# A change to a kernel

A Trainium2 kernel in raw Bass. Each change is traced through the code before it is run; then its result is given, and at the end why.

## The inputs

From the reference program:

~~~python
kernel_name = 'mk_seq_postln_d2_jaxref_r4_3e02f0'
~~~

The reference program's inputs, by name, type and shape:

~~~text
L0_attn_sequence: float32 [1, 4096, 256]
L0_attn_A: float32 [256, 16]
L0_attn_W_B: float32 [16, 256]
L0_attn_b_B: float32 [16]
L0_attn_W_C: float32 [16, 256]
L0_attn_b_C: float32 [16]
L0_attn_W_Delta: float32 [1, 256]
L0_attn_b_Delta: float32 [1]
L0_attn_bias_Delta: float32 [1]
L0_ffn_Wr: float32 [256, 32]
L0_ffn_br: float32 [32]
L0_ffn_Wg_s: float32 [256, 128]
L0_ffn_bg_s: float32 [128]
L0_ffn_Wu_s: float32 [256, 128]
L0_ffn_bu_s: float32 [128]
L0_ffn_Wd_s: float32 [128, 256]
L0_ffn_bd_s: float32 [256]
L0_ffn_Wg: float32 [32, 256, 128]
L0_ffn_bg: float32 [32, 128]
L0_ffn_Wu: float32 [32, 256, 128]
L0_ffn_bu: float32 [32, 128]
L0_ffn_Wd: float32 [32, 128, 256]
L0_ffn_bd: float32 [32, 256]
L1_attn_in_proj_w: float32 [1024, 256]
L1_attn_conv_w: float32 [512, 4]
L1_attn_conv_b: float32 [512]
L1_attn_x_proj_w: float32 [96, 512]
L1_attn_dt_proj_w: float32 [512, 64]
L1_attn_dt_proj_b: float32 [512]
L1_attn_A_log: float32 [512, 16]
L1_attn_D_param: float32 [512]
L1_attn_out_proj_w: float32 [256, 512]
L1_ffn_Wm: float32 [256, 256]
L1_ffn_bm: float32 [256]
L1_ffn_expert_emb: float32 [32, 16]
L1_ffn_W1: float32 [16, 32, 128]
L1_ffn_b1: float32 [16, 128]
L1_ffn_W2: float32 [16, 128, 32]
L1_ffn_b2: float32 [16, 32]
L1_ffn_Wo: float32 [256, 256]
L1_ffn_bo: float32 [256]
~~~

## The kernel

This version passes the check below. Parts that the changes do not touch are left out, as marked.

~~~python
from contextlib import ExitStack
import concourse.bass as bass
from concourse import mybir
ALU = mybir.AluOpType
ACT = mybir.ActivationFunctionType
F32 = mybir.dt.float32
AX_X = mybir.AxisListType.X
P = 128
CH = 512
N_STATE = 16
DPT = P // N_STATE
QUAD = 32
# ... lines 13 to 16 left out
class Norm:
# ... lines 18 to 46 left out
    def centre(self, dve, c, bank):
# ... lines 48 to 51 left out
        for half in range(2):
            self.nc.vector.tensor_tensor(self.zc[:, half], src[:, half], bank,
                                         ALU.subtract).then_inc(self.zc_ready, 1)
# ... lines 55 to 70 left out
        at = c % (self.xT.shape[2] // CH)
# ... lines 72 to 77 left out
def layer0(nc, xT, k, wa, wb, next_weights):
# ... lines 79 to 97 left out
    with ExitStack() as ctx:
# ... lines 99 to 148 left out
        loaded = sem("loaded")
# ... lines 150 to 197 left out
        LOADS = 10 * 16
# ... lines 199 to 289 left out
        def _(pe):
# ... lines 291 to 376 left out
            def iteration(i, s):
                for n in range(STEPS):
# ... lines 379 to 384 left out
                    elif n == NT and below(i, NCH - 1):
# ... lines 386 to 392 left out
                    if n % NQ == 2 and n < NT:
                        for t in range(n - 6, n - 2):
                            if t >= 0 and below(i, NCH):
                                add_states(i, t)
                            elif t < 0 and below(i, NCH + 1) and not is_int(i, 0):
# ... lines 398 to 427 left out
            pe.wait_ge(loaded, LOADS)
# ... lines 429 to 582 left out
        def _(pool):
            def find_error(c):
                pool.wait_ge(soft, c * 5 + 4)
                nc.gpsimd.tensor_tensor(err[:], e_abs[:], err[:], ALU.subtract).then_inc(step_part, 1)
# ... lines 587 to 593 left out
            def low_a(c, m):
                pool.wait_ge(xa_high, c * 2 + m + 1)
                rows, of = slice(P // 2, P), slice(2 * m, 2 * m + 2)
                nc.gpsimd.tensor_tensor(xa[rows, of, :], raw_x[rows], xa[rows, of, :].bitcast(F32), ALU.subtract
# ... lines 598 to 604 left out
            def split_gu(n, g):
                slot = (n - OFF) % RING
                pool.wait_ge(gu_high, g + 1)
                nc.gpsimd.tensor_tensor(gu[1][:, slot, :], raw_gu[:, slot, :], gu[0][:, slot, :].bitcast(F32),
                                        ALU.subtract).then_inc(gu_low, 1)
            def split_dn(n, g):
                slot = (n - OFF) % RING
                pool.wait_ge(dn_high, g + 1)
                nc.gpsimd.tensor_tensor(dn[1][:, slot, :], raw_d[:, slot, 0:D], dn[0][:, slot, :].bitcast(F32),
                                        ALU.subtract).then_inc(dn_low, 1)
            def split_inner(e, g):
                pool.wait_ge(dn_low, g + 1)
                pool.wait_ge(in_high, g + 1)
                nc.gpsimd.tensor_tensor(parts[1][:, e % RING, :], inner[:, e % RING, :],
                                        parts[0][:, e % RING, :].bitcast(F32), ALU.subtract).then_inc(in_low, 1)
            def iteration(i, s):
                for n in range(STEPS):
# ... lines 622 to 636 left out
                    if n == Q_LOGITS + 1 and has(i, "logits"):
                        pool.wait_ge(xb_high, i)
                        nc.gpsimd.tensor_tensor(xb[1][:, 1 - s], xT[:, :, cols(i - 1)],
                                                xb[0][:, 1 - s].bitcast(F32), ALU.subtract).then_inc(xb_low, 1)
# ... lines 641 to 656 left out
        def _(dve):
# ... lines 658 to 729 left out
            def share(i):
                c = i - 1
                nc.vector.tensor_tensor(rest[:], aff[:], rest[:], ALU.subtract).then_inc(route, 1)
# ... lines 733 to 776 left out
            def centre_a(i):
                dve.wait_ge(work_ready, item(i, "mean_a") + 1)
                for half in range(2):
                    nc.vector.tensor_tensor(zc[:, half], za[:, half], work_ps[:], ALU.subtract
# ... lines 781 to 783 left out
            def centre_b(i):
# ... lines 785 to 787 left out
                for half in range(2):
                    nc.vector.tensor_tensor(zc[:, half], zb[:, half], work_ps[:], ALU.subtract
# ... lines 790 to 792 left out
            dve.wait_ge(loaded, LOADS)
# ... lines 794 to 804 left out
class ScanWeights:
    LOADS = 7 * 16
# ... lines 807 to 818 left out
        self.w, self.loaded = w, ctx.enter_context(nc.semaphore("c_loaded"))
# ... lines 820 to 822 left out
        in_w, x_w, dt_w, out_w, conv_w, vecs, a_cols, loaded = self.all
# ... lines 824 to 830 left out
def layer1_scan(nc, xT, k, w, weights):
# ... lines 832 to 845 left out
    with ExitStack() as ctx:
# ... lines 847 to 855 left out
        in_w, x_w, dt_w, out_w, conv_w, vecs, a_cols, loaded = weights.all
# ... lines 857 to 915 left out
        LOADS = ScanWeights.LOADS
# ... lines 917 to 940 left out
        def _(pe):
            def project_x(r, m):
                if m == 0:
                    if is_int(r, 1):
                        pe.wait_ge(dtp_left, NM)
                    elif not is_int(r, 0):
                        pe.wait_ge(gp_left, (r - 1) * NM)
                elif m == 1:
# ... lines 949 to 979 left out
            def project_dt(r, m):
                if m == 0:
                    pe.wait_ge(xd_left, r * 2 + 2)
                elif m == 1:
# ... lines 984 to 992 left out
            def project_gate(c, m, first, last):
# ... lines 994 to 996 left out
                elif m == 1:
# ... lines 998 to 1049 left out
            def chunk(c, s, first, last):
                r, t = c + 1, 1 - s
                for q in range(NU):
                    if q + 1 < NU:
                        spread_b(c, s, q + 1)
                    elif not last:
# ... lines 1056 to 1058 left out
                    elif q < 2 and not first:
                        add_states(c - 1, NU + q - 2)
                    if not last:
                        if q < 4:
                            project_x(r, q)
                        elif q < 12:
                            convolve(r, (q - 4) // 2, ((0, 1), (2, 3))[q % 2])
                        elif q in (14, 15):
                            project_u(r, t, ((0, 1), (2, 3))[q % 2])
                        elif 18 <= q < 22:
                            project_dt(r, q - 18)
                    if not first:
                        if q in (12, 13):
                            project_out(c - 1, 0, ((0, 1), (2, 3))[q % 2], last)
                        elif q in (16, 17):
# ... lines 1074 to 1084 left out
            pe.wait_ge(loaded, LOADS)
# ... lines 1086 to 1101 left out
        def _(act):
# ... lines 1103 to 1142 left out
            def first_exp_abs(pair):
                ms = slice(pair * PAIR, (pair + 1) * PAIR)
# ... lines 1145 to 1150 left out
            def first_log(pair):
                ms = slice(pair * PAIR, (pair + 1) * PAIR)
# ... lines 1153 to 1173 left out
            def chunk(c, s, first, last):
                r, t = c + 1, 1 - s
                for q in range(NU):
# ... lines 1177 to 1186 left out
                    elif not first:
# ... lines 1188 to 1195 left out
                    if not last:
                        if 5 <= q < 9:
                            leave_x(r, q - 5)
                        elif q in (10, 12, 14, 16):
                            leave_conv(r, t, (q - 10) // 2)
                        elif q == 17:
                            keep_halo(r)
                            activate_u(r, t)
                        elif q == 20:
                            leave_x_dbl(r, t)
                        elif 23 <= q < 27:
# ... lines 1207 to 1217 left out
            act.wait_ge(loaded, LOADS)
# ... lines 1219 to 1237 left out
        def _(pool):
            def pair_of(pair):
                return slice(pair * PAIR, (pair + 1) * PAIR)
            def low(r, s):
                pool.wait_ge(xd_left, r * 2 + 2)
                nc.gpsimd.tensor_tensor(b_parts[BLO:, s, :], x_dbl[BLO:, :], b_parts[BLO:, s, :].bitcast(F32),
                                        ALU.subtract).then_inc(b_low, 1)
                pool.wait_ge(b_low, r + 1)
            def log_error(r, s, pair):
                ms = pair_of(pair)
                pool.wait_ge(w_ready, 7 if is_int(r, 0) else r * 8 + 6)
                nc.gpsimd.tensor_tensor(dtu[:, s, ms], e[:, ms], dtu[:, s, ms], ALU.subtract).then_inc(err_ready, 1)
# ... lines 1250 to 1305 left out
        def _(dve):
# ... lines 1307 to 1325 left out
            def first_input():
                ms = slice(0, PAIR)
                dve.wait_ge(w_ready, 3)
                nc.vector.tensor_tensor(dtu[:, 0, ms], e[:, ms], dtu[:, 0, ms], ALU.subtract).then_inc(err_ready, 1)
# ... lines 1330 to 1351 left out
            def centre(c):
# ... lines 1353 to 1355 left out
                for half in range(2):
                    src = z[:, half] if c >= 0 else xT[:, half, bass.ts(NCH - 1, CH)]
                    nc.vector.tensor_tensor(zc[:, half], src, bank_b[:], ALU.subtract).then_inc(zc_ready, 1)
# ... lines 1359 to 1381 left out
            dve.wait_ge(loaded, LOADS)
# ... lines 1383 to 1391 left out
            for rows in (slice(RANK, BLO), slice(BLO, P)):
                one = k["ident"][rows, rows.start:rows.start + N_STATE]
                nc.vector.tensor_copy(sel_b[rows], one.unsqueeze(2).broadcast_to([BLO - RANK, N_STATE, P])
# ... lines 1395 to 1405 left out
def layer1_experts(nc, xT, k, w):
# ... lines 1407 to 1409 left out
    HEADS, DH, E, INNER = 8, 32, w["w1"].shape[1], w["w1"].shape[2]
    assert DH == QUAD and INNER == P and HEADS * DH == 2 * P and HEADS * E == P
    F32R = mybir.dt.float32r
    GROUPS = 2
    HPG = HEADS // GROUPS
    NU = E * GROUPS
# ... lines 1416 to 1418 left out
    HEAD0, LOGITS, TURN, BACK = GROUPS, GROUPS + HEADS, GROUPS + HEADS + 1, GROUPS + HEADS + 2
# ... lines 1420 to 1423 left out
    def small(c, u):
        if c + 1 < NCH:
            if u in U_HALF:
                yield "item", c + 1, u - U_HALF[0]
            yield from (("item", c + 1, HEAD0 + j) for j in range(HEADS) if U_HEAD[j] == u)
# ... lines 1429 to 1447 left out
    number = {use: i for i, use in enumerate(ring_uses)}
    assert len(number) == len(ring_uses)
    with ExitStack() as ctx:
# ... lines 1451 to 1458 left out
        w_dram = nc.dram_tensor("d_w_scratch", (2, GROUPS, HPG, E, CH), F32, kind="Internal").ap()
        raw = sb("raw", [P, E * INNER])
        emb_raw = sb("emb_raw", [P, E])
        w1 = sb("w1", [P, E, INNER], F32R)
        emb = sb("emb", [P, HEADS, P], F32R)
        w2 = sb("w2", [P, E, DH])
        b1 = sb("b1", [P, E])
        b2 = sb("b2", [P, E])
# ... lines 1467 to 1473 left out
        order = sb("order", [P, E])
        heads = sb("heads", [P, 2, HEADS, CH], F32R)
        logit = sb("logit", [P, CH])
        probs = sb("probs", [P, BPC * HEADS, E])
        key = sb("key", [P, BPC * HEADS, E])
        mask = sb("mask", [P, BPC * HEADS, E])
        stat = sb("stat", [P, BPC * HEADS])
# ... lines 1481 to 1486 left out
        loaded = sem("loaded")
        sel_ready = sem("sel_ready")
        split_ready = sem("split_ready")
# ... lines 1490 to 1496 left out
        emb_ready = sem("emb_ready")
# ... lines 1498 to 1509 left out
        NSPLIT = 6
# ... lines 1511 to 1513 left out
        LOADS = 8 * 16
        @block.sync
        def _(sp):
# ... lines 1517 to 1519 left out
            sp.dma_start(raw[:], w["w1"].rearrange("p e i -> p (e i)")).then_inc(loaded, 16)
            sp.dma_start(emb_raw[:], w["emb"]).then_inc(loaded, 16)
# ... lines 1522 to 1530 left out
            def spread(c, s, q):
# ... lines 1532 to 1535 left out
                src = w_dram[s, q % GROUPS, :, q // GROUPS, :].unsqueeze(1).broadcast_to([HPG, DH, CH])
# ... lines 1537 to 1553 left out
        def _(pe):
            def take(kind, c, i=0):
                at = number[kind, c, i]
                if at >= 2:
# ... lines 1558 to 1560 left out
                    elif kind == "out":
                        pe.wait_ge(norm.z_ready, c * 2 + i + 1 + norm.FREE)
                    elif kind == "mean":
                        pe.wait_ge(norm.zc_ready, c * 2 + 4)
                    elif kind == "var":
                        pe.wait_ge(norm.log_ready, c + 2)
                    elif i < HEAD0:
                        pe.wait_ge(low_ready, c * GROUPS + i + 1)
                    elif i < LOGITS:
                        pe.wait_ge(head_ready, c * HEADS + i - HEAD0 + 1)
                    elif i == LOGITS:
                        pe.wait_ge(logit_kept, c + 1)
                    elif i == TURN:
# ... lines 1574 to 1576 left out
            def product(c, s, i):
# ... lines 1578 to 1582 left out
                elif i == LOGITS:
                    pe.wait_ge(head_ready, (c + 1) * HEADS)
# ... lines 1585 to 1589 left out
                elif i < LOGITS:
                    g, j = (i - HEAD0) // HPG, (i - HEAD0) % HPG
                    for part in range(2):
                        last = nc.tensor.matmul(work_ps[:], sel[:, j, part, :], parts[:, g, part, :],
                                                start=(part == 0), stop=(part == 1))
                elif i == LOGITS:
                    for g in range(HEADS):
                        last = nc.tensor.matmul(work_ps[:], emb[:, g, :], heads[:, s, g, :],
                                                start=(g == 0), stop=(g == HEADS - 1))
                elif i == TURN:
                    pe.wait_ge(logit_kept, c + 1)
                    for b in range(BPC):
                        last = nc.tensor.transpose(work_ps[:, b * P:(b + 1) * P], logit[:, b * P:(b + 1) * P],
                                                   k["ident"])
                else:
                    pe.wait_ge(route, (c + 1) * ROUTE)
                    for b in range(BPC):
                        last = nc.tensor.transpose(
                            work_ps[:, b * P:(b + 1) * P],
                            probs[:, b * HEADS:(b + 1) * HEADS, :].rearrange("p g e -> p (g e)"), k["ident"])
                last.then_inc(work_ready, 1)
            def up(c, s, q, r):
                e, g = q // GROUPS, q % GROUPS
                if q == 0 and r == 0:
                    pe.wait_ge(head_ready, (c + 1) * HEADS)
                pe.wait_ge(gelu_ready, c * 2 * NU + 2 * q + r + 1)
                for j in range(2):
                    last = nc.tensor.matmul(up_ps[(2 * q + r + c * 2 * NU) % UP][:, j, :], w1[:, e, :], heads[:, s, g * HPG + 2 * r + j, :],
                                            start=True, stop=True)
                last.then_inc(up_ready, 1)
            def down(c, q):
                e = q // GROUPS
                take("down", c, q)
                pe.wait_ge(gelu_ready, c * 2 * NU + 2 * q + 2 + UP)
                for j in range(HPG):
                    last = nc.tensor.matmul(bank("down", c, q)[j * DH:(j + 1) * DH, :], w2[:, e, :],
                                            hmid[:, (2 * q + j // 2) % HM, j % 2, :], start=True, stop=True)
                last.then_inc(down_ready, 1)
            def project_out(c, s, half):
                take("out", c, half)
                pe.wait_ge(add_ready, (c + 1) * NADD)
                for g in range(GROUPS):
                    last = nc.tensor.matmul(bank("out", c, half)[:], out_w[:, g, half * P:(half + 1) * P], acc[:, s, g, :],
                                            start=(g == 0), stop=(g == GROUPS - 1))
                last.then_inc(out_ready, 1)
            def mean(c):
                take("mean", c)
                norm.mean(pe, c, bank("mean", c)[:])
            def variance(c):
                take("var", c)
                norm.variance(pe, c, bank("var", c)[:])
            def small_product(s, kind, c, i):
                if kind == "item":
                    product(c, s, i)
                elif kind == "out":
                    project_out(c, s, i)
                else:
                    mean(c)
            def chunk(c, s, first, last):
                for u in range(PAIRS):
                    between = list(small(c, u))
                    up(c, s, 2 * u, 0)
                    up(c, s, 2 * u, 1)
                    if len(between) >= 1:
                        small_product(1 - s, *between[0])
                    up(c, s, 2 * u + 1, 0)
                    if len(between) == 2:
                        small_product(1 - s, *between[1])
                    if u != U_OUT:
                        up(c, s, 2 * u + 1, 1)
                    for q in (2 * u - 2, 2 * u - 1):
                        if q >= 0:
                            down(c, q)
                        elif not first:
                            down(c - 1, NU + q)
                    if u == U_VAR and not first:
                        variance(c - 2)
                    if u == U_OUT:
                        up(c, s, 2 * u + 1, 1)
            pe.sem_inc(down_ready, HM // 2)
            pe.wait_ge(heads_loaded, 3 * 16)
            for i in range(ITEMS):
# ... lines 1672 to 1680 stand in the diff
            variance(NCH - 2)
            project_out(NCH - 1, 1, 0)
            project_out(NCH - 1, 1, 1)
            mean(NCH - 1)
            variance(NCH - 1)
        @block.scalar
        def _(act):
            def high(c, g):
                act.wait_ge(work_ready, c * ITEMS + g + 1)
                nc.scalar.activation(parts[:, g, 0, :], bank("item", c, g)[:], ACT.Identity, bias=heads_b[:, g:g + 1]
                                     ).then_inc(high_ready, 1)
            def keep_logits(c):
                act.wait_ge(work_ready, c * ITEMS + LOGITS + 1)
                nc.scalar.copy(logit[:], bank("item", c, LOGITS)[:]).then_inc(logit_kept, 1)
            def exp(c):
                act.wait_ge(route, c * ROUTE + 2)
                nc.scalar.activation(probs[:], probs[:], ACT.Exp).then_inc(exp_ready, 1)
            def keep_weights(c):
                act.wait_ge(work_ready, (c + 1) * ITEMS)
                act.wait_ge(w_stored, c * 16)
                nc.scalar.copy(w_t[:], bank("item", c, BACK)[:]).then_inc(wt_ready, 1)
            def chunk(c, s, first, last):
                for q in range(NU):
                    e = q // GROUPS
                    for r in range(2):
                        act.wait_ge(up_ready, c * 2 * NU + 2 * q + r + 1)
                        if r == 0:
                            act.wait_ge(down_ready, c * NU + q + 1)
                        nc.scalar.activation(hmid[:, (2 * q + r) % HM],
                                             up_ps[(2 * q + r + c * 2 * NU) % UP][:], ACT.Gelu,
                                             bias=b1[:, e:e + 1]).then_inc(gelu_ready, 1)
                        if r == 1 and not last:
                            for g in range(GROUPS):
                                if q == 2 * U_HALF[g]:
                                    high(c + 1, g)
                    if q == Q_SQUARE:
                        norm.square(act, c - 1)
                    if q == Q_EXP:
                        if not first:
                            norm.deviation(act, c - 2, bank("var", c - 2)[:])
                        if not last:
                            exp(c + 1)
                    if not last:
                        if q == 2 * U_LOGITS:
                            keep_logits(c + 1)
                        if q == 2 * U_BACK:
                            keep_weights(c + 1)
            act.wait_ge(heads_loaded, 3 * 16)
            act.sem_inc(gelu_ready, UP)
            for g in range(GROUPS):
                high(0, g)
            act.wait_ge(loaded, LOADS)
            keep_logits(0)
            exp(0)
            keep_weights(0)
            over_chunks(act, NCH, chunk)
            norm.deviation(act, NCH - 2, bank("var", NCH - 2)[:])
            norm.square(act, NCH - 1)
# ... lines 1739 to 1767 stand in the diff
                    pool.wait_ge(prod_ready, c * NU + q + 1 + EO)
                    if q >= 2 * GROUPS:
# ... lines 1770 to 1777 stand in the diff
            def low(c, g):
                dve.wait_ge(high_ready, c * GROUPS + g + 1)
                nc.vector.scalar_tensor_tensor(out=parts[:, g, 1, :], in0=bank("item", c, g)[:], scalar=heads_b[:, g:g + 1],
                                               in1=parts[:, g, 0, :].bitcast(F32),
                                               op0=ALU.add, op1=ALU.subtract).then_inc(low_ready, 1)
            def keep_head(c, s, i):
                dve.wait_ge(work_ready, c * ITEMS + HEAD0 + i + 1)
                nc.vector.tensor_copy(heads[:, s, i, :], bank("item", c, HEAD0 + i)[:]).then_inc(head_ready, 1)
            def per_head(a):
                return a.unsqueeze(2).broadcast_to([P, BPC * HEADS, E])
            def step(c, n, ins):
                ins.then_inc(route, 1)
                dve.wait_ge(route, c * ROUTE + n)
            def route_max(c):
                dve.wait_ge(work_ready, c * ITEMS + TURN + 1)
                turned = bank("item", c, TURN)[:].rearrange("p (g e) -> p g e", e=E)
                step(c, 1, nc.vector.reduce_max(stat[:], turned, axis=AX_X))
                step(c, 2, nc.vector.tensor_tensor(probs[:], turned, per_head(stat[:]), ALU.subtract))
            def route_pick(c, n):
                if n == 0:
                    dve.wait_ge(exp_ready, c + 1)
                    step(c, 3, nc.vector.reduce_sum(stat[:], probs[:], axis=AX_X))
                    step(c, 4, nc.vector.reciprocal(stat[:], stat[:]))
                elif n == 1:
                    step(c, 5, nc.vector.tensor_tensor(probs[:], probs[:], per_head(stat[:]), ALU.mult))
                elif n == 2:
                    step(c, 6, nc.vector.tensor_tensor(
                        key[:], probs[:], order[:].unsqueeze(1).broadcast_to([P, BPC * HEADS, E]), ALU.mult))
                elif n == 3:
                    step(c, 7, nc.vector.reduce_max(stat[:], key[:], axis=AX_X))
                elif n == 4:
                    step(c, 8, nc.vector.tensor_tensor(mask[:], key[:], per_head(stat[:]), ALU.is_lt))
                    step(c, 9, nc.vector.tensor_tensor(mask[:], mask[:], key[:], ALU.mult))
                elif n == 5:
                    step(c, 10, nc.vector.reduce_max(stat[:], mask[:], axis=AX_X))
                else:
                    nc.vector.tensor_tensor(mask[:], key[:], per_head(stat[:]), ALU.is_ge).then_inc(picked, 1)
                    dve.wait_ge(picked, c + 1)
                    step(c, 11, nc.vector.tensor_tensor(probs[:], probs[:], mask[:], ALU.mult))
            def weigh(c, s, q):
                e, g = q // GROUPS, q % GROUPS
                dve.wait_ge(w_loaded[q % WR], (c * (NU // WR) + q // WR + 1) * 16)
                dve.wait_ge(down_ready, c * NU + q + 1 + HM // 2)
                if q < GROUPS:
                    out = acc[:, s, g, :]
                else:
                    dve.wait_ge(add_ready, c * NADD + max(q - PR - GROUPS + 1, 0))
                    out = prod[:, q % PR, :]
                nc.vector.scalar_tensor_tensor(out=out, in0=bank("down", c, q)[:], scalar=b2[:, e:e + 1],
                                               in1=w_rep[:, q % WR, :], op0=ALU.add, op1=ALU.mult
                                               ).then_inc(prod_ready, 1)
            def residual(c, half):
                dve.wait_ge(out_ready, c * 2 + half + 1)
                norm.add_residual(dve, c, half, bank("out", c, half)[:], out_b[:, half:half + 1])
            def chunk(c, s, first, last):
                for q in range(NU + 1):
                    u = (q + 1) // 2
                    if q % 2 == 1:
                        if not last:
                            if u in U_HALF:
                                low(c + 1, u - U_HALF[0])
                            for i in range(HEADS):
                                if u == U_HEAD[i]:
                                    keep_head(c + 1, 1 - s, i)
                            if u == U_TURN:
                                route_max(c + 1)
                        if not first:
                            if u == U_OUT:
                                residual(c - 1, 0)
                                residual(c - 1, 1)
                        if u == U_MEAN:
                            norm.centre(dve, c - 1, bank("mean", c - 1)[:])
                    if q >= 1:
                        weigh(c, s, q - 1)
                    if q == Q_SCALE and not first:
                        norm.scale(dve, c - 2)
                    for n in range(PICKS):
                        if not last and q == Q_PICK + (0, 0, 0, 0, 1, 2, 2)[n]:
                            route_pick(c + 1, n)
            dve.wait_ge(heads_loaded, 3 * 16)
# ... lines 1858 to 1862 left out
            for i in range(HEADS):
                keep_head(0, 0, i)
            dve.wait_ge(emb_ready, 3 * HEADS)
# ... lines 1866 to 1882 left out
        loaded = ctx.enter_context(nc.semaphore("x_loaded"))
# ... lines 1884 to 1977 left out
~~~

## The check

Each version is built for the chip and then run in the instruction-level simulator with its race detector on. The run must end, and the outputs must be finite and agree with the reference within bounds. A version can fail by a data race, a semaphore race, a deadlock, NaN or inf, wrong values, a read of memory that it has not written, or a refusal by the build. The simulator fills memory that was never written with NaN and refuses most reads of bytes that still belong to an earlier tile.

## Change 1, to the kernel above

~~~diff
--- before.py
+++ after.py
@@ -1672,9 +1672,9 @@
                 if i == HEAD0:
                     pe.wait_ge(sel_ready, 1)
                 if i == LOGITS:
-                    pe.wait_ge(split_ready, NSPLIT)
                     pe.wait_ge(emb_ready, 3 * HEADS)
                 product(0, 0, i)
+            pe.wait_ge(split_ready, NSPLIT)
             over_chunks(pe, NCH, chunk)
             down(NCH - 1, NU - 2)
             down(NCH - 1, NU - 1)
@@ -1739,29 +1739,29 @@
             norm.deviation(act, NCH - 1, bank("var", NCH - 1)[:])
         @block.gpsimd
         def _(pool):
-            def split_weights(n):
-                if n == 0:
-                    pool.wait_ge(loaded, LOADS)
-                    nc.gpsimd.memset(emb[:].bitcast(F32), 0.0).then_inc(split_ready, 1)
-                    nc.gpsimd.tensor_copy(w1[:], raw[:].rearrange("p (e i) -> p e i", e=E)).then_inc(split_ready, 1)
-                elif n == 1:
-                    pool.wait_ge(split_ready, 2)
+            def split_embedding():
+                pool.wait_ge(loaded, LOADS)
+                nc.gpsimd.memset(emb[:].bitcast(F32), 0.0).then_inc(split_ready, 1)
+                pool.wait_ge(split_ready, 1)
+                for g in range(HEADS):
+                    nc.gpsimd.tensor_copy(emb[:, g, g * E:(g + 1) * E], emb_raw[:]).then_inc(emb_ready, 1)
+                pool.wait_ge(emb_ready, HEADS)
+                for n, i in enumerate((1, 3)):
+                    rows = slice(i * DH, (i + 1) * DH)
+                    nc.gpsimd.tensor_tensor(emb_raw[rows], emb_raw[rows], emb[rows, 0, 0:E].bitcast(F32),
+                                            ALU.subtract).then_inc(split_ready, 1)
+                    pool.wait_ge(split_ready, 2 + n)
                     for g in range(HEADS):
-                        nc.gpsimd.tensor_copy(emb[:, g, g * E:(g + 1) * E], emb_raw[:]).then_inc(emb_ready, 1)
-                elif n < 4:
-                    i = (1, 3)[n - 2]
+                        nc.gpsimd.tensor_copy(emb[rows, g, g * E:(g + 1) * E], emb_raw[rows]).then_inc(emb_ready, 1)
+                    pool.wait_ge(emb_ready, (2 + n) * HEADS)
+            def split_up_weights():
+                nc.gpsimd.tensor_copy(w1[:], raw[:].rearrange("p (e i) -> p e i", e=E)).then_inc(split_ready, 1)
+                pool.wait_ge(split_ready, 4)
+                for n, i in enumerate((1, 3)):
                     rows = slice(i * DH, (i + 1) * DH)
-                    pool.wait_ge(emb_ready, HEADS)
                     nc.gpsimd.tensor_tensor(w1[rows], raw[rows].rearrange("p (e i) -> p e i", e=E),
                                             w1[rows].bitcast(F32), ALU.subtract).then_inc(split_ready, 1)
-                    nc.gpsimd.tensor_tensor(emb_raw[rows], emb_raw[rows], emb[rows, 0, 0:E].bitcast(F32),
-                                            ALU.subtract).then_inc(split_ready, 1)
-                else:
-                    pool.wait_ge(split_ready, NSPLIT)
-                    for i in (1, 3):
-                        rows = slice(i * DH, (i + 1) * DH)
-                        for g in range(HEADS):
-                            nc.gpsimd.tensor_copy(emb[rows, g, g * E:(g + 1) * E], emb_raw[rows]).then_inc(emb_ready, 1)
+                    pool.wait_ge(split_ready, 5 + n)
             def chunk(c, s, first, last):
                 for q in range(GROUPS, NU):
                     g = q % GROUPS
@@ -1770,8 +1770,8 @@
                         pool.wait_ge(add_ready, c * NADD + q - 2 * GROUPS + 1)
                     nc.gpsimd.tensor_tensor(acc[:, s, g, :], acc[:, s, g, :], prod[:, q % PR, :], ALU.add
                                             ).then_inc(add_ready, 1)
-            for n in range(5):
-                split_weights(n)
+            split_embedding()
+            split_up_weights()
             over_chunks(pool, NCH, chunk)
         @block.vector
         def _(dve):
~~~

### Trace

1. Hunks in order.
 - PE preamble: `pe.wait_ge(split_ready, NSPLIT)` leaves the `i == LOGITS` branch and goes after the item loop, before `over_chunks(pe, NCH, chunk)`. Touches `split_ready`; concerns readers of `emb` and `w1`.
 - Pool definitions: `split_weights(n)` becomes `split_embedding()` and `split_up_weights()`. Touches `emb`, `emb_raw`, `w1`, `raw`, `split_ready`, `emb_ready`, `loaded`.
 - Pool calls: the five-trip loop becomes two calls, still before `over_chunks(pool, ...)`.

2. Sizes. `HEADS * E == P` with HEADS = 8 gives E = 16. `INNER` = 128, `DH` = 32, NSPLIT = 6, LOADS = 128. Slices `g*E:(g+1)*E` run 0:16 to 112:128. Rows are 32:64 for i = 1 and 96:128 for i = 3. No shape, slice or dtype differs from the removed lines.

3. Do the semaphore totals still reach the waited values? Running Pool by hand:
 - wait `loaded` 128; memset makes split_ready 1; wait 1.
 - eight copies make emb_ready 8; wait 8.
 - n = 0, i = 1: subtract makes split_ready 2; wait 2 + 0 = 2; eight copies make emb_ready 16; wait (2+0)*8 = 16.
 - n = 1, i = 3: subtract makes 3; wait 3; eight copies make 24; wait 24.
 - w1 copy makes 4; wait 4; subtract makes 5; wait 5; subtract makes 6; wait 6.

 The finals are 6 = NSPLIT and 24 = 3 * HEADS. Every Pool wait equals exactly the increments issued before it, so each means that all earlier ones have completed, and none can be met by a later instruction.

4. Could consecutive Pool instructions overtake each other? The Trainium skill's GPSIMD page warns that consecutive Pool instructions are no barrier between the Q7 cores and says to put a wait on the producer's completion semaphore between them. Pair by pair:
 - memset of `emb`, then copies into it: `pool.wait_ge(split_ready, 1)` stands between.
 - eight copies read `emb_raw` and write disjoint column blocks of `emb`; then the subtract reads `emb[rows, 0, 0:E]` and rewrites `emb_raw[rows]`. `pool.wait_ge(emb_ready, HEADS)` covers both the read of `emb` and the overwrite of `emb_raw`.
 - subtract, then copies from `emb_raw[rows]`: `pool.wait_ge(split_ready, 2 + n)`.
 - copies for rows 32:64, then the subtract for rows 96:128: disjoint partitions, and emb_ready 16 is waited anyway.
 
 The embedding chain is fully ordered.

5. Same question for `w1`. The copy of `raw` into `w1` comes after the embedding work with no shared buffer. The old code kept copy and subtract apart through split_ready 2 and then emb_ready; those waits went, and `pool.wait_ge(split_ready, 4)` replaces them. Is 4 really the copy? The three earlier increments are memset and two `emb_raw` subtracts, all waited up to 3, so the fourth can only be the copy. The two w1 subtracts touch rows 32:64 and 96:128 and are separated by the wait for 5. `raw` is only read here.

6. Values. Before: `emb` rows of quadrants 1 and 3 become the residue of `emb_raw` against the rounded copy, taken from `emb[rows, 0, 0:E]`. Now: is head 0's block still the rounded high part when the subtract for i = 3 reads it? The i = 1 copies wrote only rows 32:64, so rows 96:128 still hold the first copy. Each quadrant is subtracted once. `w1` likewise has one copy and one residue per quadrant. Same numbers as before.

7. Operands. Pool reads and writes only SBUF. The subtract takes `emb_raw[rows]` and `emb[rows, 0, 0:E].bitcast(F32)` starting on the same partition, as in the removed lines. Outputs to `emb` and `w1` remain F32R tiles. Nothing new for the build to refuse.

8. PE at LOGITS: `matmul(work_ps[:], emb[:, g, :], heads[...])` now has only `pe.wait_ge(emb_ready, 3 * HEADS)` for `emb`. Does 24 imply the zeroed columns? The copies start after the memset was waited, and emb_ready is raised only by them, so 24 implies memset, first copies and residue copies. The moved wait is not needed for this read.

9. PE readers of `w1`. Only `up` reads it: `w1[:, e, :]`. `up` is called inside `chunk`, reached through `over_chunks`; the preamble calls `product(0, 0, i)`, whose printed branches read `sel`, `parts`, `emb`, `heads`, `logit` and `probs`. The moved wait for 6 stands before the first `up(0, 0, 0, 0)` on PE's own queue, after both w1 subtracts. That closes the riskiest access.

10. Does another engine rely on the old meaning of emb_ready 24, which used to come after all w1 work? DVE has `dve.wait_ge(emb_ready, 3 * HEADS)` before left-out lines. The printed routing uses `probs`, `key`, `mask`, `stat`, each with its own `sb` call, and `order`. If `order` arrives under `loaded`, 24 still implies it, since Pool waits LOADS first. `weigh` follows `down_ready` for real products, which follow GELU and `up`, hence split_ready 6. No printed line makes DVE touch `raw` or `w1`; the unseen lines cannot be judged.

11. A cycle? Pool's setup waits only on `loaded` and its own increments. PE waits for 6 after TURN and BACK, which need ACT and DVE routing; neither of those waits in print on `split_ready` or on a chunk product of PE. ACT may reach `up_ready` early and simply waits. Pool's `over_chunks` starts after 6 and needs `prod_ready`, downstream of PE. No loop closes.

12. Weighing. All printed orders hold, with the sums equal to the waits. The riskiest new access is the first `up` on `w1`, now finished later than the embedding; `pe.wait_ge(split_ready, NSPLIT)` before `over_chunks` closes it. What is left is an unseen reader or alias keyed to the older order. The forecast is a pass.

Verdict before the run: it passes the check (chance of passing: 95 in 100).

### Result

The version passed the check.

## Why change 1 passed

A near version failed with a data race:

~~~text
RaceCondition: Serialization hazard (Pool instruction with Q7 core 0 reading SBUF partitions 32-47 then Pool instruction with Q7 core 2 reading SBUF partitions 32-47): the earlier instruction is Pool instruction #1460 and engine Pool is only synchronized with Pool instructions through #1452 when the current instruction issues; two Q7 cores both reading, or both writing, the same 16 SBUF partitions at the same time can corrupt data and hang the Pool engine (seen on trn2 hardware). Make the Pool engine wait for the earlier instruction's completion before it issues the current one.
Earlier instruction:
[cut]
~~~

From that version to this one:

~~~diff
--- before.py
+++ after.py
@@ -1747,20 +1747,20 @@
                     nc.gpsimd.tensor_copy(emb[:, g, g * E:(g + 1) * E], emb_raw[:]).then_inc(emb_ready, 1)
                 pool.wait_ge(emb_ready, HEADS)
-                for i in (1, 3):
+                for n, i in enumerate((1, 3)):
                     rows = slice(i * DH, (i + 1) * DH)
                     nc.gpsimd.tensor_tensor(emb_raw[rows], emb_raw[rows], emb[rows, 0, 0:E].bitcast(F32),
                                             ALU.subtract).then_inc(split_ready, 1)
-                pool.wait_ge(split_ready, 3)
-                for i in (1, 3):
-                    rows = slice(i * DH, (i + 1) * DH)
+                    pool.wait_ge(split_ready, 2 + n)
                     for g in range(HEADS):
                         nc.gpsimd.tensor_copy(emb[rows, g, g * E:(g + 1) * E], emb_raw[rows]).then_inc(emb_ready, 1)
+                    pool.wait_ge(emb_ready, (2 + n) * HEADS)
             def split_up_weights():
                 nc.gpsimd.tensor_copy(w1[:], raw[:].rearrange("p (e i) -> p e i", e=E)).then_inc(split_ready, 1)
                 pool.wait_ge(split_ready, 4)
-                for i in (1, 3):
+                for n, i in enumerate((1, 3)):
                     rows = slice(i * DH, (i + 1) * DH)
                     nc.gpsimd.tensor_tensor(w1[rows], raw[rows].rearrange("p (e i) -> p e i", e=E),
                                             w1[rows].bitcast(F32), ALU.subtract).then_inc(split_ready, 1)
+                    pool.wait_ge(split_ready, 5 + n)
             def chunk(c, s, first, last):
                 for q in range(GROUPS, NU):
~~~

The order most easily lost is between Pool instructions that share no buffer but start on different partitions. Q7 cores count from the operand's start partition. The embedding copies with `rows` 32:64 therefore put core 0 on partitions 32-47, while the `w1` copy, starting at 0, puts core 2 there. The message states the deciding rule: two cores both reading, or both writing, the same 16 partitions at once can corrupt data and hang the engine.

In the near version nothing between those copies and `nc.gpsimd.tensor_copy(w1[:], raw[:]...)` waits for them; `pool.wait_ge(split_ready, 4)` comes after that copy. The cut message names core 0, then core 2, on 32-47. The pair is likely the eighth copy of the i = 1 group (#1460, eight past #1452, likely the last subtract) and the `w1` copy.

Here `pool.wait_ge(emb_ready, (2 + n) * HEADS)` waits for 16 and then 24, so all 24 copies are complete before the `w1` copy issues. `pool.wait_ge(split_ready, 5 + n)` likewise finishes the `w1` subtracts before the start-0 work on `acc`. Without it, the chain split_ready 6, `up`, GELU, `down`, `prod_ready` appears to order them too (not run).

On a chip. No chip run of this version is shown, and a pass in the simulator leaves that open.

The trace in hindsight. The forecast was right. Steps 3 and 4 decided it: the hand count shows emb_ready waited at 16 and 24 before the `w1` copy issues. Step 5 passes the risky pair with "no shared buffer", which is true but is not the test that caught the near version: two Q7 cores both reading, or both writing, one group of 16 partitions at the same time suffice. Step 4 applies the Trainium skill's GPSIMD warning about reads of another core's writes, and the trace never compares start partitions between instructions (step 7 does so only for the operands of one subtract), so it reaches the protecting wait without its reason. Step 12 ranks `up` reading `w1` as riskiest; the near failure was on Pool. Step 10 leaves the unseen DVE lines open; the pass settles that doubt for the simulator only.

To carry over. When Pool setup work is reordered, compare the start partitions of Pool instructions, not only of neighbouring ones, even if they share no buffer, and find a completion wait or an explicit drain between any two whose different Q7 cores read, or write, the same 16 partitions.
